# A change to a kernel

A Trainium2 kernel in raw Bass. Each change is traced through the code before it is run; then its result is given, and at the end why.

## The kernel

This version passes the check below. Parts that the changes do not touch are left out, as marked.

~~~python
import numpy as np
import concourse.bass as bass
from concourse import mybir
from contextlib import ExitStack
F32, F16, I32 = mybir.dt.float32, mybir.dt.float16, mybir.dt.int32
ALU = mybir.AluOpType
ACT = mybir.ActivationFunctionType
AX = mybir.AxisListType
P = 128
NODES, EDGES = 3125, 103125
BLOCKS = -(-NODES // P)
NPAD = BLOCKS * P
WIN = 20
RWIN = 19
TILES = -(-EDGES // P)
# ... lines 16 to 22 stand in the diff
F16_TOP = 60000.0
SCALE = 16.0
PAIR_SCALE0 = 1024.0
PAIR_TOP = 30000.0
EPS = 1e-5
PAIRS = EDGE_TILES // GT // 2
SLOT_TILES = 7
SLOTS = SLOT_TILES * P
CAP = 32
SPARE_AT, LAST_AT = 24 * CAP, 25 * CAP
PIECES = 3
SPARE_PAD = 1
ACROSS = 20
FIVE = 5
LANES = FIVE * 25
FIVES = -(-PAIRS // FIVE)
SPREAD = [(q, q * ACROSS, min(PAIRS, (q + 1) * ACROSS)) for q in range(-(-PAIRS // ACROSS))]
TAIL_AT = 4630
KEY_AT = 400
class Tally:
    def __init__(self, sem):
        self.sem, self.n, self.loop = sem, 0, None
    def inc(self, ins):
        ins.then_inc(self.sem, 1)
        self.n += 1
        return ins
    def enter(self, i, per):
        self.loop = (i, per, self.n)
    def leave(self, iterations):
        i, per, n0 = self.loop
        assert self.n - n0 == per, (self.n - n0, per)
        self.n, self.loop = n0 + per * iterations, None
    def now(self):
        return self.n if self.loop is None else self.loop[0] * self.loop[1] + self.n
    def link(self, eng, ins):
        self.inc(ins)
        eng.wait_ge(self.sem, self.now())
        return ins
class Prog:
    def __init__(self, nc, ctx, dram):
# ... lines 63 to 66 left out
        self.h16 = sb("h16", [P, BLOCKS, 2, HID], F16)
        self.work = sb("work", [P, 4 * 5 * HID], F32)
        self.wts = sb("wts", [P, 2, HID], F32)
        self.rows = sb("rows", [P, 3, HID], F32)
        self.ident = sb("ident", [P, P], F32)
        self.cols = sb("cols", [P, 4, BLOCKS], F32)
# ... lines 73 to 75 left out
        self.csig = sb("csig", [P, BLOCKS], F32)
        self.psum = ctx.enter_context(nc.psum_tensor("psum", [P, 8, 512], F32))
        self.n_sem, self.live = 0, []
        self.at = 0
    def sem(self, name):
# ... lines 81 to 86 stand in the diff
        self.nc.all_engine_barrier()
        self.live = []
    def carve(self, start=None):
        if start is not None:
            self.at = start
        whole = self.arena[:, :].bitcast(F32)
        def piece(words, dt=F32, parts=P):
            a = whole[0:parts, self.at:self.at + words]
            self.at += words
            assert self.at <= BLOCKS * NPAD // 2, self.at
            return a if dt == F32 else a.bitcast(dt)
        return piece
class Bodies:
    def __init__(self):
        self.of = {}
    def sync(self, f):
        self.of["sync"] = f
    def gpsimd(self, f):
        self.of["gpsimd"] = f
    def scalar(self, f):
        self.of["scalar"] = f
    def vector(self, f):
        self.of["vector"] = f
    def tensor(self, f):
        self.of["tensor"] = f
def run(p, fast, general=None):
    def body(name):
        def both(e):
# ... lines 115 to 119 left out
            asked = e.value_load(p.flag[0:1, 0:1], min_val=0, max_val=1)
# ... lines 121 to 128 left out
        at = dict(sync=block.sync, gpsimd=block.gpsimd, scalar=block.scalar, vector=block.vector, tensor=block.tensor)
# ... lines 130 to 133 left out
class Serial:
    def __init__(self, p, steps, iterations):
        self.steps, self.iterations = steps, iterations
        self.done, self.dma, self.passed = p.sem("steps"), p.sem("gathered"), p.sem("passed")
    def body(self, e, me):
# ... lines 139 to 154 left out
def held(eng, sem, value, passed):
    eng.wait_ge(sem, value)
    eng.sem_inc(passed)
def bcast(ap, parts, at, n):
    return ap.rearrange("p (n o) -> p n o", o=1).to_broadcast([parts, n, at])
def prepare(p, t):
    nc, d = p.nc, p.d
    s_ld, s_io, s_ps = p.sem("loaded"), p.sem("iota"), p.sem("summed")
    s_sq = p.sem("sqrt")
    block = Bodies()
# ... lines 165 to 176 left out
    def _(e):
        big = dict(allow_small_or_imprecise_dtypes=True)
        e.iota(t.iota_f, [[1, REL * WIN]], base=0, channel_multiplier=0, **big).then_inc(s_io, 1)
        e.iota(t.iota_h, [[1, SLOTS]], base=0, channel_multiplier=0, **big).then_inc(s_io, 1)
        e.memset(p.ident[:, :], 0.0).then_inc(s_io, 1)
        e.wait_ge(s_io, 3)
        e.affine_select(out=p.ident[:, :], in_=p.ident[:, :], compare_op=ALU.not_equal, fill=1.0,
                        base=0, pattern=[[-1, P]], channel_multiplier=1).then_inc(s_io, 1)
# ... lines 185 to 206 left out
        groups = TILES // GT + 1
# ... lines 208 to 230 left out
    def _(e):
        e.wait_ge(s_ld, 13 * 16)
        e.wait_ge(s_sq, 1)
        e.activation(t.sig[:, 0:3], t.sig[:, 0:3], ACT.Exp, scale=-1.0).then_inc(s_sq, 1)
    @block.tensor
    def _(e):
        e.wait_ge(s_sq, 1)
        e.matmul(p.psum[0:1, 0, 0:8], t.ones[:, 0:1], t.bad[:, :], start=True, stop=True).then_inc(s_ps, 1)
# ... lines 239 to 247 left out
    def _(e):
        big = dict(allow_small_or_imprecise_dtypes=True)
        e.iota(t.gen_iota, [[1, GW]], base=0, channel_multiplier=0, **big).then_inc(s_go, 1)
        e.iota(t.gen_starts, [[GW, NW]], base=0, channel_multiplier=0, **big).then_inc(s_go, 1)
def count_relations_general(p, t):
    s_go = p.sem("constants")
    block = Bodies()
# ... lines 255 to 259 left out
        at = t.cnt[:, k * GW:(k + 1) * GW]
# ... lines 261 to 264 left out
    s_z = p.sem("zeroed")
    @block.vector
    def _(e):
        e.wait_ge(s_go, 2)
        e.memset(t.cnt, 0.0).then_inc(s_z, 1)
        e.wait_ge(s_z, 1)
        loop.body(e, "vector")
    @block.tensor
    def _(e):
        loop.body(e, "tensor")
    return block
def edge_weights_general(p, t):
    nc, d = p.nc, p.d
    s_dg, s_sq, s_st = p.sem("degrees"), p.sem("root"), p.sem("stored")
    block = Bodies()
# ... lines 280 to 294 left out
    def _(e):
        store_weights(e, p, t, s_dg, s_st)
    @block.vector
    def _(e):
        v = Tally(p.sem("tail"))
        loop.body(e, "vector")
        finish_weights(e, v, p, t, s_dg, s_sq)
    @block.scalar
    def _(e):
        root_of_degree(e, t, s_dg, s_sq)
    @block.tensor
    def _(e):
        sum_degrees(e, p, t, s_dg)
        loop.body(e, "tensor")
# ... lines 309 to 317 left out
def finish_degrees(e, v, p, t, s_dg, s_sq):
    e.wait_ge(s_dg, 1)
    v.link(e, e.tensor_scalar(t.deg, p.psum[:, 7, 0:BLOCKS], 1.0, None, ALU.add))
    e.sem_inc(s_dg)
    e.wait_ge(s_sq, 1)
    inverse_root(v, e, t.degr, t.deg, t.degt)
    for k, f in ((1, SCALE), (3, 1 / SCALE)):
        v.inc(e.tensor_scalar(p.cols[:, k, :], t.degr, f, None, ALU.mult))
    e.wait_ge(v.sem, v.n)
def root_of_degree(e, t, s_dg, s_sq):
    e.wait_ge(s_dg, 2)
    e.activation(t.degr, t.deg, ACT.Sqrt).then_inc(s_sq, 1)
def sum_degrees(e, p, t, s_dg):
    for b in range(BLOCKS):
# ... lines 332 to 439 stand in the diff
    v.link(e, e.tensor_tensor(tmp, out, out, ALU.mult))
    v.link(e, e.tensor_tensor(tmp, tmp, value, ALU.mult))
    v.link(e, e.tensor_scalar(tmp, tmp, -0.5, 1.5, ALU.mult, ALU.add))
    v.link(e, e.tensor_tensor(out, out, tmp, ALU.mult))
def moments(v, e, x, stats, mv, n, passed):
    for k in range(n):
        v.inc(e.bn_stats(stats[:, k, :], x[:, k, :]))
    held(e, v.sem, v.now(), passed)
# ... lines 448 to 467 stand in the diff
        e.wait_ge(s_v, 1)
        e.dma_start(t.x[0:NODES - whole, BLOCKS - 1, :], d["x"][whole:NODES, :]).then_inc(s_ld, 16)
        e.wait_ge(s_sq, 3)
        e.dma_start(d["x_pad"].rearrange("(b p) f -> p b f", p=P), t.x).then_inc(s_st, 16)
        e.dma_start(d["h16_0"].rearrange("(b p) h f -> p b (h f)", p=P),
                    t.h0[:, :, :, :].rearrange("p b h f -> p b (h f)")).then_inc(s_st, 16)
        e.wait_ge(s_st, 32)
    @block.vector
    def _(e):
# ... lines 477 to 479 left out
        moments(v, e, t.x, t.stats, t.mv, BLOCKS, p.sem("passed"))
        v.link(e, e.tensor_scalar(t.var, t.mv[:, :, 1], EPS, None, ALU.add))
        e.sem_inc(s_sq)
        e.wait_ge(s_sq, 2)
# ... lines 484 to 488 left out
        e.wait_ge(s_v, v.n)
        v.link(e, e.tensor_scalar(t.h0[:, :, 0, :], t.y, 0.0, None, ALU.max))
        v.link(e, e.scalar_tensor_tensor(t.h0[:, :, 1, :], t.y, 0.0, t.h0[:, :, 0, :], ALU.max, ALU.subtract))
        e.sem_inc(s_sq)
    @block.scalar
    def _(e):
# ... lines 495 to 501 stand in the diff
    t.y = c(BLOCKS * RF).rearrange("p (b f) -> p b f", b=BLOCKS)
    t.h0 = c(BLOCKS * RF, F16).rearrange("p (b h f) -> p b h f", b=BLOCKS, h=2)
    t.stats = c(BLOCKS * 6).rearrange("p (b s) -> p b s", b=BLOCKS)
# ... lines 505 to 510 stand in the diff
def adjacency_memory(p, t):
    h = p.h16[:, :, :, :].rearrange("p a b c -> p (a b c)").bitcast(F32)
    w = p.work[:, :]
    n = AT * BLOCKS * WIN // 2
    m = AT * P // 2
    t.slof, t.keyf = h[:, 0:TPAD], h[:, TPAD:2 * TPAD]
    at = 2 * TPAD
# ... lines 518 to 522 left out
    t.gbase = w[:, 0:GPAD].bitcast(I32)
# ... lines 524 to 526 left out
    rest = GPAD + n + 2 * m
    t.away = w[:, rest:rest + ASCAL * P // 2].bitcast(F16).rearrange("p (k n) -> p k n", k=ASCAL)
    rest += ASCAL * P // 2
    c = BLOCKS * WIN // 2
    t.counts = [h[:, at + k * c:at + (k + 1) * c] for k in range(2)] + [
        w[:, rest + k * c:rest + (k + 1) * c] for k in range(2)]
# ... lines 533 to 535 left out
    t.oh_s = [a.bitcast(F16).rearrange("p (k n) -> p k n", k=AT) for a in t.oh_s]
    t.counts = [a.bitcast(F16) for a in t.counts]
def build_adjacency(p, t):
    G = AT // GT
    ROUNDS = EDGE_TILES // AT
# ... lines 541 to 548 stand in the diff
    passed = p.sem("passed")
    block = Bodies()
    @block.sync
    def _(e):
        e.sem_inc(s_put, 16)
        with e.Fori(0, ROUNDS) as i:
            e.wait_ge(s_cv, i + 2)
            e.dma_start(d["pull"][bass.ds(i, 1)].rearrange("g p n -> p (g n)"), t.put).then_inc(s_put, 16)
        e.wait_ge(s_sk, ROUNDS + 2)
        e.dma_start(d["slot_keys"][:, :], t.keys_of_slots).then_inc(s_out, 16)
        e.wait_ge(s_put, 16 * ROUNDS + 16)
# ... lines 560 to 571 stand in the diff
        e.wait_ge(s_ad, v.n)
        n0 = v.n
        regs = [e.alloc_register(f"adj_base{k}") for k in range(2 * G)]
        e.sem_inc(s_st)
        e.sem_inc(s_cv)
        e.sem_inc(s_sk, 2)
        def keys(r, par):
            e.wait_ge(s_key, r * NKEY + 1)
            e.wait_ge(s_src, r + 1)
            e.tensor_copy(t.stage[:, par, :, :], t.columns[:, :, bass.ds(r * AT, AT)]).then_inc(s_st, 1)
            e.wait_ge(s_st, r + 2)
            e.wait_ge(s_mm, r * G + 1)
            for k in range(AT):
                e.tensor_scalar(t.oh_k[par][:, k, :], t.iota_h[:, 0:WIDE], t.stage[:, par, 1, k:k + 1], None,
                                ALU.is_equal).then_inc(s_key, 1)
# ... lines 587 to 606 left out
        def adds(r, par, before):
            for g in range(G):
                base = e.snap(regs[par * G + g], min_val=0, max_val=NODES - 1)
                e.wait_ge(s_ct, r * G + g + 2 * G + 1)
                at = adj[:, :, bass.ds(base, WIN)]
                e.tensor_tensor(at, t.counts[par * G + g].rearrange("p (b w) -> p b w", b=BLOCKS), at, ALU.add).then_inc(s_ad, 1)
                e.wait_ge(s_ad, before + g + 1)
# ... lines 614 to 639 left out
    def _(e):
        e.sem_inc(s_ct, 2 * G)
        e.sem_inc(s_src, 2)
        def sources(r, par):
# ... lines 644 to 691 left out
        def place(r, par):
            e.wait_ge(s_slot, r * GT + GT)
            e.wait_ge(s_sk, r + 1)
            for c0, c1, bank in ((0, 512, 4 + 2 * par), (512, SLOTS, 5 + 2 * par)):
                for k in range(GT):
                    m = e.matmul(p.psum[:, bank, 0:c1 - c0], t.oh_s[par][:, GT + k, :], t.oh_slot[k][:, c0:c1],
                                 start=(k == 0), stop=(k == GT - 1))
            m.then_inc(s_gm, 1)
# ... lines 700 to 722 left out
GB = 5
GROUPS = BLOCKS // GB
GN = GB * P
def general_gcn_memory(p):
    t = Bag()
    edges = edge_columns(p)
# ... lines 729 to 733 left out
    t.pick, t.halves, t.row = c(1, I32), c(HID, F16), c(HID)
# ... lines 735 to 762 left out
    block = Bodies()
    for name in layers[0].of:
        def body(e, name=name):
            for layer in layers:
                layer.of[name](e)
        block.of[name] = body
    return block
def gcn_layer(p, l, fast, before):
# ... lines 771 to 773 left out
    KH = fin // P
# ... lines 775 to 777 left out
    work = p.work[:, :]
# ... lines 779 to 787 left out
    stats = ln[:, 0:6 * GB].rearrange("p (b s) -> p b s", b=GB)
    mv = ln[:, 30:40].rearrange("p (b s) -> p b s", b=GB)
    var, rstd, tmp, cs, ds = ln[:, 40:45], ln[:, 45:50], ln[:, 50:55], ln[:, 55:60], ln[:, 60:65]
    spare = ln[:, 65:66]
    csig = p.csig[:, :]
    bank = p.psum[:, :, :].rearrange("p a b -> p (a b)")
    s_w, s_tb, s_pr, s_wm, s_v, s_a, s_vq, s_st, s_x = (p.sem(n) for n in (
        "weights", "tables", "products", "weighted", "node_ops", "scalar_ops", "asked", "stored", "x"))
    s_hi, s_z = p.sem("high_halves"), p.sem("sums_out")
    s_next = [] if last else [p.sem("next_inputs") for _ in range(GROUPS - 1)]
    s_in = (before.inputs if before else [p.sem("inputs") for _ in range(GROUPS - 1)]) + [p.sem("last_input")]
    passed = p.sem("passed")
    NA = 1 if last else 3
    PARTS = (0, 2), (2, GB)
# ... lines 802 to 807 left out
        loop, s_go = general_aggregate(p, t, l, KH), p.sem("constants")
    block = Bodies()
# ... lines 810 to 1053 left out
    t.root, t.bias = c(RF), c(1)
# ... lines 1055 to 1064 left out
    parts, done = [], None
    for stage in range(4):
        part, done = relation_setup(p, t) if stage == 0 else relation_layer_general(p, t, stage - 1, done)
        parts.append(part)
    block = Bodies()
    for name in parts[0].of:
        def body(e, name=name):
            for part in parts:
                part.of[name](e)
        block.of[name] = body
# ... lines 1075 to 1079 left out
    block = Bodies()
# ... lines 1081 to 1093 left out
    def _(e):
        big = dict(allow_small_or_imprecise_dtypes=True)
        e.iota(t.iota, [[1, REL]], base=0, channel_multiplier=0, **big).then_inc(s_io, 1)
        e.iota(t.gen_iota, [[1, GW]], base=0, channel_multiplier=0, **big).then_inc(s_io, 1)
        e.iota(t.gen_starts, [[GW, NW]], base=0, channel_multiplier=0, **big).then_inc(s_io, 1)
    @block.vector
    def _(e):
        e.wait_ge(s_ld, 4 * 16)
        e.tensor_copy(t.gen_types, t.rels).then_inc(s_ev, 1)
        e.tensor_copy(t.gen_to, t.dsti).then_inc(s_ev, 1)
        for g in range(7):
            n = min(4, BLOCKS - 4 * g)
            e.wait_ge(s_tr, g + 1)
            e.tensor_copy(t.ht[:, g * 512:g * 512 + n * P], p.psum[:, g, 0:n * P]).then_inc(s_ev, 1)
    @block.tensor
    def _(e):
        e.wait_ge(s_r, 16)
        for b in range(BLOCKS):
            m = e.transpose(p.psum[:, b // 4, (b % 4) * P:(b % 4 + 1) * P], t.hrows[:, b, :], p.ident[:, :])
            if b % 4 == 3 or b == BLOCKS - 1:
                m.then_inc(s_tr, 1)
# ... lines 1115 to 1137 left out
        at = t.acc[:, k * GW:(k + 1) * GW]
# ... lines 1139 to 1142 left out
def relation_layer_general(p, t, l, before):
# ... lines 1144 to 1148 left out
    block = Bodies()
# ... lines 1150 to 1159 left out
        to = d["out"] if last else d[f"rows_{l + 1}"]
        parts = [(g, 4 * g, min(BLOCKS, 4 * g + 4)) for g in range(7)]
        whole = BLOCKS - 1 if last else BLOCKS
# ... lines 1163 to 1172 left out
    def _(e):
        e.wait_ge(before, 1)
        loop.body(e, "gpsimd")
    @block.vector
    def _(e):
# ... lines 1178 to 1189 left out
        for g in range(7):
            n = min(4, BLOCKS - 4 * g)
            e.wait_ge(s_fr, g + 2)
            part = p.psum[:, g, 0:n * P].rearrange("p (b f) -> p b f", b=n)
# ... lines 1194 to 1216 left out
def slot_memory(p, t):
# ... lines 1218 to 1220 left out
    at = TAIL_AT + n
    half = SLOTS // 2
    w = p.work[:, :]
    free = t.work_used
# ... lines 1225 to 1227 left out
    keys = (PAIRS * SLOT_TILES + 1) // 2
# ... lines 1229 to 1235 left out
def rank_memory(p, t):
# ... lines 1237 to 1240 left out
    t.place, t.base, t.over, t.tmp = (c(PAIRS * GT) for _ in range(4))
    t.code, t.bits, t.first = (c(PAIRS * GT, I32) for _ in range(3))
    t.start, t.piece = c(PAIRS * GT), c(PAIRS * GT)
    t.lower, t.every, t.none, t.raised = (c(P // 2, F16) for _ in range(4))
    def lanes(words, dt=F32):
# ... lines 1246 to 1255 left out
    t.wrong, t.wrong16, t.high = lanes(2), lanes(1, F16)[:, 0:1], lanes(1)
    t.blocks_i = c(PIECES * FIVES, I32)[0:FIVE]
    return t
def slots(p, t):
    nc, d = p.nc, p.d
# ... lines 1261 to 1267 stand in the diff
    def grid(a):
        return a.rearrange("p (g k) -> p g k", k=GT)
    def flat(a):
        return a.rearrange("p g b -> p (g b)")
    counted = p.psum[0:LANES, 6, 0:FIVES]
    before = p.psum[0:LANES, 6, 32:32 + FIVES]
# ... lines 1274 to 1277 left out
    def _(e):
        e.sem_inc(s_asked)
        e.wait_ge(s_bk, 1)
        e.dma_start(d["spare"][0:1, SPARE_PAD:].rearrange("o (c j s) -> (o j) c s", j=FIVE, s=PIECES),
                    t.blocks_i.rearrange("p (c s) -> p c s", s=PIECES)).then_inc(s_st, 16)
        e.wait_ge(s_st, 16)
    @block.gpsimd
    def _(e):
        ones = ((t.lower, 1.0), (t.every, 1.0), (t.none, 0.0), (t.raised, 512.0), (t.below, 1.0), (t.until, 1.0), (t.member, 1.0))
        for tile, value in ones:
            e.memset(tile, value).then_inc(s_io, 1)
# ... lines 1289 to 1297 left out
        e.wait_ge(s_io, 11)
        for tile in (t.below, t.until):
            v = tile.rearrange("p (j b) -> p j b", b=BLOCKS)
            e.affine_select(out=v, in_=v, compare_op=ALU.is_ge, fill=0.0, base=0, pattern=[[-BLOCKS, FIVE], [0, BLOCKS]],
# ... lines 1302 to 1307 stand in the diff
        iota = t.iota_f[:, 0:BLOCKS].rearrange("p (o b) -> p o b", o=1).to_broadcast([P, PAIRS, BLOCKS])
        for k in range(GT):
            e.tensor_tensor(t.ohb[:, k], bcast(odd(t.shif)[:, :, k], P, BLOCKS, PAIRS), iota, ALU.is_equal).then_inc(s_oh, 1)
        v.inc(e.tensor_copy(t.ident16, p.ident[0:LANES, 0:LANES]))
        v.inc(e.tensor_scalar(grid(t.base), odd(t.shif), BLOCKS - 1.5, float(CAP), ALU.is_gt, ALU.mult))
# ... lines 1313 to 1315 left out
        e.wait_ge(s_ct, 1)
# ... lines 1317 to 1326 left out
        for q, g0, g1 in SPREAD:
# ... lines 1328 to 1343 left out
        for q, g0, g1 in SPREAD:
# ... lines 1345 to 1377 left out
    def _(e):
# ... lines 1379 to 1381 left out
        for c in range(FIVES):
            g0, g1 = c * FIVE, min(PAIRS, (c + 1) * FIVE)
# ... lines 1384 to 1388 left out
        for to, tri in ((before, t.below), (upto, t.until)):
# ... lines 1390 to 1392 left out
        at = 0
        for q, g0, g1 in SPREAD:
# ... lines 1395 to 1397 left out
            for k in range(GT):
                if at >= 6:
                    e.wait_ge(s_used, at - 5)
                to = p.psum[:, at % 6, 0:n]
# ... lines 1402 to 1412 left out
NG = EDGE_TILES // GT
KEYS = REL * RWIN
BATCH = 8
HALF = BATCH // 2
TURN = 2 * BATCH
TP = TURN // 2
TURNS = NG // TURN
REST = NG - TURNS * TURN
RP = REST // 2
NB = 2 * TURNS + 2
G_AHEAD = 4
CHUNKS = [(c, 4 * c, min(BLOCKS, 4 * c + 4)) for c in range(7)]
TURN_BANK = (0, 1, 3, 4, 5)
# ... lines 1426 to 1429 left out
PARTS = HALF
# ... lines 1431 to 1435 left out
    t.rows = c(NPAD).rearrange("p (b f) -> p b f", b=BLOCKS)
    t.ht, t.acc = c(NPAD), c(NPAD)
    t.wr = c(REL * RF).rearrange("p (r o) -> p r o", r=REL)
    t.root, t.bias = c(RF), c(1)
# ... lines 1440 to 1442 left out
    t.pick, t.keys, t.skeys = c(TP * GT, I32), c(TP * GT), c(TP * SLOT_TILES)
    t.gbase = c(GPAD, I32)
# ... lines 1445 to 1454 left out
    t.winv = [p.work[:, q * KEYS * BATCH:(q + 1) * KEYS * BATCH].rearrange("p (g n) -> p g n", g=BATCH) for q in range(2)]
    return t
def relations(p, t):
    d = p.d
    s_ix, s_ky, s_io, s_r0, s_p0, s_x1, s_on, s_tb, s_sb = (p.sem(n) for n in (
        "sources", "keys", "iota", "rows", "pairs", "x1", "ones", "slot_keys", "spare"))
    s_w = p.sem("weights")
    s_wi = [p.sem(f"inverses{k}") for k in range(TP)]
    s_got = [p.sem(f"gathered{k}") for k in range(TP)]
    s_pl = [p.sem(f"pulled{k}") for k in range(G_AHEAD)]
    s_pk, s_oh, s_mm, s_ev, s_ot, s_ad = (p.sem(n) for n in ("picked", "onehots", "sums", "means", "outputs", "added"))
    s_ga, s_gv = p.sem("slots_filled"), p.sem("slots_taken")
    s_tr, s_ht, s_hi, s_lo, s_so = (p.sem(n) for n in ("turned", "columns", "high", "rows_ready", "stored"))
    s_rt, s_rv, s_ab, s_bd, s_sc = (p.sem(n) for n in ("root", "root_added", "absolute", "bounds", "scales"))
    passed = p.sem("passed")
    block = Bodies()
# ... lines 1471 to 1475 left out
    def _(e):
        e.dma_start(t.skey, d["slot_keys"][:, :]).then_inc(s_tb, 16)
        e.dma_start(t.idx, d["src_pt"][:, 0:EDGE_TILES]).then_inc(s_ix, 16)
        e.dma_start(t.key, d["key_pt"][:, 0:EDGE_TILES]).then_inc(s_ky, 16)
        e.dma_start(t.rows, d["rows_0"].rearrange("(b p) f -> p b f", p=P)).then_inc(s_r0, 16)
        e.dma_start(t.pairs, d["pair_0"].rearrange("(b p) h f -> p b (h f)", p=P)).then_inc(s_p0, 16)
        e.dma_start(t.gbase, d["gbase"].partition_broadcast(P)).then_inc(s_ky, 16)
        e.dma_start(t.spare[0:1, SPARE_PAD:], d["spare"][:, SPARE_PAD:SPARE_PAD + PIECES * PAIRS]).then_inc(s_sb, 16)
        def weights(l):
# ... lines 1485 to 1499 stand in the diff
        e.dma_start(t.rows, d["x1"].rearrange("(b p) f -> p b f", p=P)).then_inc(s_x1, 16)
# ... lines 1501 to 1522 stand in the diff
                e.wait_ge(s_ot, l * NB + NB)
                weights(l + 1)
            to = d["out"] if last else d[f"pair_{l + 1}"]
            for c, b0, b1 in CHUNKS:
                e.wait_ge(s_lo, 7 * l + c + 1)
# ... lines 1528 to 1530 left out
                elif b1 < BLOCKS:
                    e.dma_start(to[b0 * P:b1 * P, :].rearrange("(b p) f -> p b f", p=P),
                                t.rows[:, b0:b1, :]).then_inc(s_so, 16)
                else:
                    e.dma_start(to[b0 * P:NODES, :], t.rows[0:NODES - b0 * P, b0, :]).then_inc(s_so, 16)
# ... lines 1536 to 1564 left out
    def _(e):
        regs = [e.alloc_register(f"spare{k}") for k in range(TP * PIECES)]
        e.sem_inc(s_mm, MM0)
        e.wait_ge(s_r0, 16)
        for c, b0, b1 in CHUNKS:
            bank = TURN_BANK[c % 5]
# ... lines 1571 to 1575 left out
        def root(l):
# ... lines 1577 to 1592 left out
        for l in range(3):
            last = l == 2
            def quad(turn, j, c):
                at = turn * TP + (l * PAIRS + j)
                slot = j % G_AHEAD
# ... lines 1598 to 1779 left out
    def _(e):
        v = Tally(p.sem("scaling"))
        regs = [e.alloc_register(f"out_base{k}") for k in range(BATCH)]
# ... lines 1783 to 1790 left out
        def onehots(j):
            for k in range(GT):
                e.tensor_scalar(t.oh[:, j % 2, k, :], t.iota[:, 0:KEYS], t.keys[:, j * GT + k:j * GT + k + 1], None,
                                ALU.is_equal).then_inc(s_oh, 1)
            for c in range(SLOT_TILES):
                at = j * SLOT_TILES + c
                e.tensor_scalar(t.soh[:, j % 2, c, :], t.iota[:, 0:KEYS], t.skeys[:, at:at + 1], None,
                                ALU.is_equal).then_inc(s_oh, 1)
        def mean(l, turn, k):
            h = k // BATCH
            e.wait_ge(s_mm, turn * TURN + (MM0 + l * NG + k + 1))
# ... lines 1802 to 1813 stand in the diff
                    e.wait_ge(s_mm, turn * TURN + (MM0 + l * NG + 2 * j))
                    onehots((j + 1) % TP)
                mean(l, turn, 2 * j)
                if h and j % HALF == HALF - 1:
                    adds(l, turn, h - 1, BATCH)
                mean(l, turn, 2 * j + 1)
        def adds(l, turn, h, groups):
            first = turn * TURN + (l * NG + h * BATCH)
            where = turn * TURN + h * BATCH
            e.load(regs[0:groups], t.gbase[0:1, bass.ds(where, groups)])
            for k in range(groups):
                base = e.snap(regs[k], min_val=0, max_val=NODES - 1)
                to = t.acc[:, bass.ds(base, RWIN)]
# ... lines 1827 to 1841 left out
        for l in range(3):
# ... lines 1843 to 1859 left out
            for c, b0, b1 in CHUNKS:
                part = p.psum[:, TURN_BANK[c % 5], 0:(b1 - b0) * P].rearrange("p (b f) -> p b f", f=RF)
                e.wait_ge(s_tr, 7 * (l + 1) + c + 1)
                if last:
                    e.tensor_tensor(t.rows[:, b0:b1, :], part, t.rows[:, b0:b1, :], ALU.add).then_inc(s_lo, 1)
                else:
                    e.wait_ge(s_hi, 7 * l + c + 1)
                    e.scalar_tensor_tensor(t.pairs[:, b0:b1, RF:], part, t.scale[:, l + 1:l + 2], t.pairs[:, b0:b1, 0:RF],
                                           ALU.mult, ALU.subtract).then_inc(s_lo, 1)
            if not last:
                e.wait_ge(s_pk, PICKS * (l + 1) + 3)
                onehots(0)
    return block
# ... lines 1873 to 1888 stand in the diff
    outside(p, t)
    slot_memory(p, t)
    c = p.carve(0)
    t.typf, t.dstf, t.shif, t.dloc, t.wgt = (c(TPAD) for _ in range(5))
    t.src, t.dst, t.typ, t.shi, t.slo = (c(TPAD, I32) for _ in range(5))
    t.gbf, t.gdiff = c(GPAD), c(GPAD)
# ... lines 1895 to 1916 stand in the diff
        make(f"h16_{l}", (NPAD, 2, RF if l == 0 else HID), F16)
    for l in range(3):
        make(f"rows_{l}", (NPAD, RF), F32)
        make(f"pair_{l}", (NPAD, 2, RF), F16)
# ... lines 1921 to 1923 left out
def build(nc, dram):
    with ExitStack() as ctx:
        p = Prog(nc, ctx, dram)
        scratch(nc, dram)
        t = edge_columns(p)
# ... lines 1929 to 1936 stand in the diff
_F32 = ["x", "g0", "g1", "g2", "beta0", "beta1", "beta2", "b0", "b1", "b2", "b3", "a0", "a1", "a2",
        "W0", "W1", "W2", "W3"]
def kernel(**inputs):
    import concourse.bacc as bacc
# ... lines 1941 to 1949 left out
    spread = np.arange(TPAD * P, dtype=np.int32) * P % NODES
    src, dst, typ = tiles(inputs["src"], spread), tiles(inputs["dst"], -1), tiles(inputs["edge_type_16"], 0)
    for name, a in (("src", src), ("dst", dst), ("typ", typ)):
        given[name + "_pt"] = np.ascontiguousarray(a.reshape(TPAD, P).T)
    gbase = dst[::GT * P].copy()
# ... lines 1955 to 1963 left out
~~~

## The check

Each version is built for the chip and then run in the instruction-level simulator with its race detector on. The run must end, and the outputs must be finite and agree with the reference within bounds. A version can fail by a data race, a semaphore race, a deadlock, NaN or inf, wrong values, a read of memory that it has not written, or a refusal by the build. The simulator fills memory that was never written with NaN and refuses most reads of bytes that still belong to an earlier tile. The race detector takes semaphore waits and drains, with what follows from them, as order. Queue order serves between TensorE's matmuls and transposes, except in the row-tile case below; on another engine it does not order a compute instruction's write after an earlier compute instruction's read, whatever the distance. It also counts as data races, when nothing orders them, two engines on one PSUM bank and 32-partition quadrant, reads included; two matmuls from different row tiles of one tiling mode into one bank and quadrant; and two Pool instructions in which different Q7 cores both read or both write the same 16 partitions, the cores being counted from each operand's start partition. A wait on an engine's compute instruction covers its earlier compute instructions. Most reads of SBUF or PSUM bytes last written under another tensor's name are refused, padding included.

## Change 1, to the kernel above

~~~diff
--- before.py
+++ after.py
@@ -16,7 +16,6 @@
 GT = 4
 TPAD = 816
 GPAD = TPAD // GT
-CHUNK = 48
 EDGE_TILES = 808
 LAST = EDGES - (TILES - 1) * P
 IN_F, HID, REL, RF = 128, 256, 16, 128
@@ -81,6 +80,10 @@
         self.n_sem += 1
         handle = self.nc.alloc_semaphore(f"{name}_{self.n_sem}")
         self.live.append(handle)
+        return handle
+    def lasting(self, name):
+        handle = self.sem(name)
+        self.live.remove(handle)
         return handle
     def end_stage(self):
         self.nc.clear_and_free_semaphores(self.live)
@@ -332,108 +335,88 @@
         m = e.matmul(p.psum[:, 7, b:b + 1], t.cnt[:, b * P:(b + 1) * P], t.ones[0:32, 0:1], start=True, stop=True)
     m.then_inc(s_dg, 1)
 def count_relations(p, t):
-    nc = p.nc
-    G = CHUNK // GT
-    ROUNDS = TPAD // CHUNK
-    s_oh, s_cp, s_mm, s_ad = (p.sem(n) for n in ("onehots", "copied", "counted", "added"))
-    passed = p.sem("passed")
+    d = p.d
+    G = 4
+    NG = EDGE_TILES // GT
+    ROUNDS = -(-NG // G)
+    HALF_AT = 25
+    PER_BANK = 6
+    WIDE = G * RWIN
+    LOAD = 12
+    PARTS = (0, HALF_AT * GT), (HALF_AT * GT, ROUNDS * GT)
+    whole = (BLOCKS - 1) * P
+    s_16, s_hot, s_rest, s_mm, s_ad, s_tail, s_x = (p.sem(n) for n in (
+        "halves", "hot", "rest", "counted", "added", "tail", "x"))
     block = Bodies()
+    def spread(a):
+        return a.rearrange("p (g m k) -> p m g k", g=G, k=GT)
+    def edges(a):
+        return a.rearrange("p (m g k) -> p m g k", g=G, k=GT)
+    def place(m):
+        return m % (8 * PER_BANK) // PER_BANK, m % PER_BANK * WIDE
+    @block.sync
+    def _(e):
+        e.dma_start(t.x[:, 0:BLOCKS - 1, :], d["x"][0:whole, :].rearrange("(b p) f -> p b f", p=P)).then_inc(s_x, 16)
+        e.wait_ge(s_tail, 1)
+        e.dma_start(t.x[0:NODES - whole, BLOCKS - 1, :], d["x"][whole:NODES, :]).then_inc(s_x, 16)
+        e.wait_ge(s_x, 32)
+    @block.gpsimd
+    def _(e):
+        e.memset(t.x[:, BLOCKS - 1, :], 0.0).then_inc(s_tail, 1)
     @block.vector
     def _(e):
-        v = Tally(s_ad)
-        regs = [e.alloc_register(f"cnt_base{k}") for k in range(G)]
-        def onehots(r):
-            e.tensor_tensor(t.all_r[:, bass.ds(r * CHUNK * 32, CHUNK * 32)].rearrange("p (t r) -> p t r", r=32),
-                            t.iota_f[:, 0:32].rearrange("p (o r) -> p o r", o=1).to_broadcast([P, CHUNK, 32]),
-                            bcast(t.typf[:, bass.ds(r * CHUNK, CHUNK)], P, 32, CHUNK), ALU.is_equal).then_inc(s_oh, 1)
-            e.tensor_tensor(t.all_c[:, bass.ds(r * CHUNK * WIN, CHUNK * WIN)].rearrange("p (t w) -> p t w", w=WIN),
-                            t.iota_f[:, 0:WIN].rearrange("p (o r) -> p o r", o=1).to_broadcast([P, CHUNK, WIN]),
-                            bcast(t.dloc[:, bass.ds(r * CHUNK, CHUNK)], P, WIN, CHUNK), ALU.is_equal).then_inc(s_oh, 1)
-        def adds(r, par):
-            e.load(regs, t.gbase[0:1, bass.ds(r * G, G)])
-            e.wait_ge(s_mm, r + 3)
+        regs = [[e.alloc_register(f"cnt_base{q}_{k}") for k in range(LOAD)] for q in range(2)]
+        e.tensor_copy(spread(t.typ16), edges(t.typf)).then_inc(s_16, 1)
+        e.tensor_copy(spread(t.dloc16), edges(t.dloc)).then_inc(s_16, 1)
+        typ, dloc = (a.rearrange("p (g n) -> p g n", g=G) for a in (t.typ16, t.dloc16))
+        e.load(regs[0], t.gbase[0:1, 0:LOAD])
+        e.wait_ge(s_16, 2)
+        for a, z in PARTS:
+            for r in range(REL):
+                e.tensor_scalar(t.hot_r[:, :, r, a:z], typ[:, :, a:z], float(r), None, ALU.is_equal)
+            for w in range(RWIN):
+                one = e.tensor_scalar(t.hot_c[:, :, w, a:z], dloc[:, :, a:z], float(w), None, ALU.is_equal)
+            one.then_inc(s_hot, 1)
+        for n in range(NG):
+            if n % LOAD == 0 and n + LOAD < NG:
+                more = min(LOAD, NG - n - LOAD)
+                e.load(regs[n // LOAD % 2 ^ 1][0:more], t.gbase[0:1, n + LOAD:n + LOAD + more])
+            m, q = n // G, n % G
+            bank, at = place(m)
+            base = e.snap(regs[n // LOAD % 2][n % LOAD], min_val=0, max_val=NODES - 1)
+            to = t.quarters[32 * q:32 * q + REL, bass.ds(base, RWIN)]
+            if q == 0:
+                e.wait_ge(s_mm, min(ROUNDS, (m // PER_BANK + 1) * PER_BANK))
+            if n >= G:
+                e.wait_ge(s_ad, n - G + 1)
+            e.tensor_tensor(to, to, p.psum[32 * q:32 * q + REL, bank, at + q * RWIN:at + (q + 1) * RWIN],
+                            ALU.add).then_inc(s_ad, 1)
+    @block.scalar
+    def _(e):
+        e.wait_ge(s_16, 1)
+        typ = t.typ16.rearrange("p (g o n) -> p g o n", g=G, o=1)
+        for a, z in PARTS:
             for g in range(G):
-                base = e.snap(regs[g], min_val=0, max_val=NODES - 1)
-                at = t.cnt[:, bass.ds(base, WIN)]
-                v.link(e, e.tensor_tensor(at, at, p.psum[0:32, par, g * WIN:(g + 1) * WIN], ALU.add))
-        onehots(0)
-        e.sem_inc(s_ad, 2 * G - 1)
-        v.n = 2 * G - 1
-        v.link(e, e.memset(t.cnt, 0.0))
-        with e.Fori(0, ROUNDS // 2) as i:
-            v.enter(i, 2 * G)
-            for par in range(2):
-                onehots(i * 2 + par + 1)
-                adds(i * 2 + par, par)
-            v.leave(ROUNDS // 2)
-        adds(ROUNDS - 1, 0)
-    @block.scalar
-    def _(e):
-        def copy(r, par):
-            held(e, s_oh, r * 2 + 2, passed)
-            held(e, s_mm, r + 1, passed)
-            e.activation(t.now_r[par], t.all_r[:, bass.ds(r * CHUNK * 32, CHUNK * 32)], ACT.Copy).then_inc(s_cp, 1)
-            e.activation(t.now_c[par], t.all_c[:, bass.ds(r * CHUNK * WIN, CHUNK * WIN)], ACT.Copy).then_inc(s_cp, 1)
-        with e.Fori(0, ROUNDS // 2) as i:
-            for par in range(2):
-                copy(i * 2 + par, par)
-        copy(ROUNDS - 1, 0)
+                e.activation(t.hot_r[:, g, REL:, a:z], typ[:, g, :, a:z].to_broadcast([P, 32 - REL, z - a]),
+                             ACT.Copy).then_inc(s_rest, 1)
     @block.tensor
     def _(e):
-        e.sem_inc(s_mm, 2)
-        def count(r, par):
-            e.wait_ge(s_cp, r * 2 + 2)
-            e.wait_ge(s_ad, r * G + G)
-            for k in range(CHUNK):
-                g = k // GT
-                m = e.matmul(p.psum[0:32, par, g * WIN:(g + 1) * WIN], t.now_r[par][:, k * 32:(k + 1) * 32],
-                             t.now_c[par][:, k * WIN:(k + 1) * WIN], start=(k % GT == 0), stop=(k % GT == GT - 1))
-            m.then_inc(s_mm, 1)
-        with e.Fori(0, ROUNDS // 2) as i:
-            for par in range(2):
-                count(i * 2 + par, par)
-        count(ROUNDS - 1, 0)
-    return block
-def window_weights(p, t):
-    nc, d = p.nc, p.d
-    NG = EDGE_TILES // GT
-    LOAD = 8
-    s_dg, s_sq, s_st, s_inv, s_key, s_win, s_seen = (p.sem(n) for n in (
-        "degrees", "root", "stored", "inverse", "keys", "windows", "copied"))
-    block = Bodies()
-    @block.sync
-    def _(e):
-        e.wait_ge(s_key, 1)
-        e.dma_start(d["key_pt"][:, :], t.wgt).then_inc(s_st, 16)
-        e.wait_ge(s_win, NG)
-        e.dma_start(d["winv"].rearrange("g r w -> r g w"), t.windows).then_inc(s_st, 16)
-        e.wait_ge(s_st, 32)
-    def copies(e, regs, first, copy):
-        for g0 in range(first, NG, 2 * LOAD):
-            n = min(LOAD, NG - g0)
-            e.load(regs[0:n], t.gbase[0:1, g0:g0 + n])
-            for k in range(n):
-                base = e.snap(regs[k], min_val=0, max_val=NODES - 1)
-                copy(t.windows[:, g0 + k, :], t.inverse[:, bass.ds(base, RWIN)]).then_inc(s_win, 1)
-    @block.vector
-    def _(e):
-        v = Tally(s_seen)
-        regs = [e.alloc_register(f"win_v{k}") for k in range(LOAD)]
-        e.scalar_tensor_tensor(t.wgt, t.typf, float(RWIN), t.dloc, ALU.mult, ALU.add).then_inc(s_key, 1)
-        v.link(e, e.tensor_scalar(t.inverse, t.cnt[0:REL, :], 1.0, None, ALU.max))
-        e.reciprocal(t.inverse, t.inverse).then_inc(s_inv, 1)
-        e.wait_ge(s_inv, 1)
-        copies(e, regs, 0, e.tensor_copy)
-        finish_degrees(e, v, p, t, s_dg, s_sq)
-    @block.scalar
-    def _(e):
-        regs = [e.alloc_register(f"win_a{k}") for k in range(LOAD)]
-        e.wait_ge(s_inv, 1)
-        copies(e, regs, LOAD, lambda out, at: e.activation(out, at, ACT.Copy))
-        root_of_degree(e, t, s_dg, s_sq)
-    @block.tensor
-    def _(e):
-        sum_degrees(e, p, t, s_dg)
+        e.wait_ge(s_hot, 1)
+        e.wait_ge(s_rest, G)
+        for m in range(ROUNDS):
+            n = min(G, NG - m * G)
+            bank, at = place(m)
+            if m == HALF_AT:
+                e.wait_ge(s_hot, 2)
+                e.wait_ge(s_rest, 2 * G)
+            if m >= 8 * PER_BANK:
+                e.wait_ge(s_ad, PER_BANK * G)
+            for k in range(GT):
+                x = e.matmul(p.psum[0:n * 32, bank, at:at + n * RWIN],
+                             t.hot_r[:, 0:n, :, m * GT + k].rearrange("p g r -> p (g r)"),
+                             t.hot_c[:, 0:n, :, m * GT + k].rearrange("p g w -> p (g w)"),
+                             start=(k == 0), stop=(k == GT - 1))
+            x.then_inc(s_mm, 1)
     return block
 def inverse_root(v, e, out, value, tmp):
     v.link(e, e.reciprocal(out, out))
@@ -448,20 +431,99 @@
     for k in range(n):
         v.inc(e.bn_aggr(mv[:, k, :], stats[:, k, :]))
     e.wait_ge(v.sem, v.now())
-ZEROED = 16
+NORM_TO = 9
+EARLY_FROM = 18
 def zero_adjacency(e, p, b0, b1):
     return e.memset(p.arena[:, b0 * NPAD:b1 * NPAD].bitcast(F32), 0.0)
-def first_norm(p, t, fast):
-    nc, d = p.nc, p.d
+def inverses_and_norm(p, t, n):
+    d = p.d
+    s_v, s_sel, s_key, s_dg, s_sq, s_x = (p.sem(k) for k in ("norm", "choice", "keys", "degrees", "roots", "x_stored"))
+    s_inv, s_y, s_hi, s_lo = (p.sem(k) for k in ("inverse", "scaled", "high", "low"))
+    s_z = p.sem("zeroed")
+    p.saved = p.lasting("saved")
+    p.saves = 16 * (2 + GROUPS)
+    block = Bodies()
+    counts = p.psum[:, 7, 0:BLOCKS * (REL + 1)].rearrange("p (b r) -> p b r", b=BLOCKS)
+    @block.sync
+    def _(e):
+        e.dma_start(d["x_pad"].rearrange("(b p) f -> p b f", p=P), t.x).then_inc(s_x, 16)
+        e.wait_ge(s_key, 1)
+        e.dma_start(d["key_pt"][:, :], t.wgt).then_inc(p.saved, 16)
+        e.wait_ge(s_inv, 2)
+        e.dma_start(d["inverse"].rearrange("(b p) r -> p b r", p=P), n.inverse).then_inc(p.saved, 16)
+        for q in range(GROUPS):
+            e.wait_ge(s_lo, q + 1)
+            e.dma_start(d["h16_0"][q * GN:q * GN + GN].rearrange("(b p) h f -> p b (h f)", p=P),
+                        n.h0[:, q * GB:q * GB + GB].rearrange("p b h f -> p b (h f)")).then_inc(p.saved, 16)
+        e.wait_ge(s_x, 16)
+    @block.gpsimd
+    def _(e):
+        e.wait_ge(s_key, 1)
+        for b in (0, 1) + tuple(range(NORM_TO, EARLY_FROM)):
+            zero_adjacency(e, p, b, b + 1).then_inc(s_z, 1)
+        e.wait_ge(s_z, 2 + EARLY_FROM - NORM_TO)
+    @block.vector
+    def _(e):
+        v = Tally(s_v)
+        e.memset(n.choice[:, REL:REL + 1], 1.0).then_inc(s_sel, 1)
+        e.tensor_reduce(n.choice[:, 0:REL], p.ident[:, :].rearrange("p (q r) -> p r q", q=4)[:, 0:REL, :], AX.X,
+                        ALU.add).then_inc(s_sel, 1)
+        e.scalar_tensor_tensor(t.wgt, t.typf, float(RWIN), t.dloc, ALU.mult, ALU.add).then_inc(s_key, 1)
+        moments(v, e, t.x, n.stats, n.mv, BLOCKS, p.sem("passed"))
+        v.inc(e.tensor_scalar(n.value[:, BLOCKS:], n.mv[:, :, 1], EPS, None, ALU.add))
+        e.wait_ge(s_dg, 1)
+        v.link(e, e.tensor_scalar(n.value[:, 0:BLOCKS], counts[:, :, REL], 1.0, None, ALU.add))
+        e.sem_inc(s_sq)
+        e.tensor_scalar(n.inverse, counts[:, :, 0:REL], 1.0, None, ALU.max).then_inc(s_inv, 1)
+        e.wait_ge(s_inv, 1)
+        e.reciprocal(n.inverse, n.inverse).then_inc(s_inv, 1)
+        e.wait_ge(s_sq, 2)
+        inverse_root(v, e, n.root, n.value, n.tmp)
+        for k, f in ((1, SCALE), (3, 1 / SCALE)):
+            v.inc(e.tensor_scalar(p.cols[:, k, :], n.root[:, 0:BLOCKS], f, None, ALU.mult))
+        e.wait_ge(v.sem, v.n)
+        v.link(e, e.tensor_tensor(n.root[:, BLOCKS:], n.root[:, BLOCKS:], p.cols[:, 1, :], ALU.mult))
+        e.wait_ge(s_x, 16)
+        for b in range(BLOCKS):
+            e.tensor_scalar(t.x[:, b, :], t.x[:, b, :], n.mv[:, b, 0:1], n.root[:, BLOCKS + b:BLOCKS + b + 1],
+                            ALU.subtract, ALU.mult).then_inc(s_y, 1)
+        for q in range(GROUPS):
+            a, z = q * GB, (q + 1) * GB
+            e.wait_ge(s_y, z)
+            e.wait_ge(s_hi, q + 1)
+            e.scalar_tensor_tensor(n.h0[:, a:z, 1, :], t.x[:, a:z, :], 0.0, n.h0[:, a:z, 0, :], ALU.max,
+                                   ALU.subtract).then_inc(s_lo, 1)
+        e.wait_ge(s_lo, GROUPS)
+    @block.scalar
+    def _(e):
+        e.wait_ge(s_sq, 1)
+        e.activation(n.root, n.value, ACT.Sqrt).then_inc(s_sq, 1)
+        for q in range(GROUPS):
+            a, z = q * GB, (q + 1) * GB
+            e.wait_ge(s_y, z)
+            e.activation(n.h0[:, a:z, 0, :], t.x[:, a:z, :], ACT.Relu).then_inc(s_hi, 1)
+    @block.tensor
+    def _(e):
+        e.wait_ge(s_sel, 2)
+        for b in range(BLOCKS):
+            m = e.matmul(counts[:, b, :], t.quarters[:, b * P:(b + 1) * P], n.choice, start=True, stop=True)
+        m.then_inc(s_dg, 1)
+    return block
+def weights_and_norm_general(p, t):
+    parts = edge_weights_general(p, t), first_norm_general(p, general_norm_memory(p))
+    block = Bodies()
+    for name in ("sync", "vector", "scalar", "tensor"):
+        def body(e, name=name):
+            for part in parts:
+                if name in part.of:
+                    part.of[name](e)
+        block.of[name] = body
+    return block
+def first_norm_general(p, t):
+    d = p.d
     s_ld, s_v, s_sq, s_st = p.sem("x"), p.sem("norm"), p.sem("roots"), p.sem("stored")
     whole = (BLOCKS - 1) * P
     block = Bodies()
-    if fast:
-        @block.gpsimd
-        def _(e):
-            s_z = p.sem("zeroed")
-            zero_adjacency(e, p, 0, ZEROED).then_inc(s_z, 1)
-            e.wait_ge(s_z, 1)
     @block.sync
     def _(e):
         e.dma_start(t.x[:, 0:BLOCKS - 1, :], d["x"][0:whole, :].rearrange("(b p) f -> p b f", p=P)).then_inc(s_ld, 16)
@@ -495,7 +557,7 @@
         e.wait_ge(s_sq, 1)
         e.activation(t.rstd, t.var, ACT.Sqrt).then_inc(s_sq, 1)
     return block
-def norm_memory(p):
+def general_norm_memory(p):
     t = Bag()
     c = p.carve(26000)
     t.x = c(BLOCKS * RF).rearrange("p (b f) -> p b f", b=BLOCKS)
@@ -505,6 +567,17 @@
     t.mv = c(BLOCKS * 2).rearrange("p (b s) -> p b s", b=BLOCKS)
     t.var, t.rstd, t.tmp = c(BLOCKS), c(BLOCKS), c(BLOCKS)
     return t
+def norm_memory(p, t):
+    n = Bag()
+    c = p.carve(t.free)
+    n.h0 = c(BLOCKS * RF, F16).rearrange("p (b h f) -> p b h f", b=BLOCKS, h=2)
+    n.stats = c(BLOCKS * 6).rearrange("p (b s) -> p b s", b=BLOCKS)
+    n.mv = c(BLOCKS * 2).rearrange("p (b s) -> p b s", b=BLOCKS)
+    n.value, n.root, n.tmp = c(2 * BLOCKS), c(2 * BLOCKS), c(2 * BLOCKS)
+    n.choice = c(REL + 1)
+    n.inverse = c(BLOCKS * REL).rearrange("p (b r) -> p b r", b=BLOCKS)
+    assert p.at <= NORM_TO * NPAD // 2, p.at
+    return n
 AT = 8
 ASCAL = 7
 NKEY = AT + AT - ASCAL
@@ -541,8 +614,9 @@
     WIDE = BLOCKS * WIN
     d = p.d
     adj = p.arena[:, :].rearrange("p (b n) -> p b n", b=BLOCKS)
-    s_z, s_src, s_key, s_mm, s_ct, s_ad, s_st, s_df = (p.sem(n) for n in (
-        "zeroed", "sources", "keys", "outer", "counts", "added", "staged", "away"))
+    p.live.append(p.saved)
+    s_go, s_z, s_src, s_key, s_mm, s_ct, s_ad, s_st, s_df = (p.sem(n) for n in (
+        "saves_landed", "zeroed", "sources", "keys", "outer", "counts", "added", "staged", "away"))
     s_s2, s_slot, s_gm, s_gv, s_cv, s_km, s_sk, s_put, s_out = (p.sem(n) for n in (
         "slots_staged", "slots", "placed", "placed_taken", "ones_kept", "slot_keys", "slot_keys_kept", "pull_stored",
         "keys_stored"))
@@ -560,12 +634,15 @@
         e.wait_ge(s_out, 16)
     @block.gpsimd
     def _(e):
-        zero_adjacency(e, p, ZEROED, ZEROED + 3).then_inc(s_z, 1)
+        e.wait_ge(p.saved, p.saves)
+        e.sem_inc(s_go)
+        zero_adjacency(e, p, 2, 5).then_inc(s_z, 1)
     @block.vector
     def _(e):
         v = Tally(s_ad)
         v.inc(e.memset(t.ones_h, 1.0))
-        zero_adjacency(e, p, ZEROED + 3, BLOCKS).then_inc(s_z, 1)
+        e.wait_ge(s_go, 1)
+        zero_adjacency(e, p, 5, NORM_TO).then_inc(s_z, 1)
         e.wait_ge(s_z, 2)
         for b in range(BLOCKS):
             v.inc(e.tensor_copy(adj[:, b, b * P:(b + 1) * P], p.ident[:, :]))
@@ -1261,7 +1338,7 @@
     s_io, s_oh, s_ct, s_ex, s_up, s_dg, s_rk, s_used = (p.sem(n) for n in (
         "constants", "blocks", "counted", "extras", "summed_up", "spread", "ranked", "used"))
     s_un, s_tb, s_wr, s_fl, s_bk, s_st = (p.sem(n) for n in ("under", "table", "wrong", "flags", "blocks_out", "stored"))
-    s_asked = p.sem("asked")
+    s_asked, s_clear = p.sem("asked"), p.sem("cleared")
     block = Bodies()
     def odd(a):
         return a[:, 0:PAIRS * 2 * GT].rearrange("p (g two k) -> p g two k", two=2, k=GT)[:, :, 1, :]
@@ -1302,6 +1379,11 @@
                             channel_multiplier=1).then_inc(s_io, 1)
         e.affine_select(out=t.member, in_=t.member, compare_op=ALU.is_ge, fill=0.0, base=0, pattern=[[-BLOCKS, FIVE]],
                         channel_multiplier=1).then_inc(s_io, 1)
+        e.wait_ge(s_ct, 1)
+        e.memset(t.quarters, 0.0).then_inc(s_clear, 1)
+        for b in range(EARLY_FROM, BLOCKS):
+            zero_adjacency(e, p, b, b + 1).then_inc(s_clear, 1)
+        e.wait_ge(s_clear, 1 + BLOCKS - EARLY_FROM)
     @block.vector
     def _(e):
         v = Tally(p.sem("slots"))
@@ -1485,15 +1567,22 @@
             e.dma_start(t.wr, d["W"][l].rearrange("r f o -> f r o")).then_inc(s_w, 16)
             e.dma_start(t.root, d["root"][l]).then_inc(s_w, 16)
             e.dma_start(t.bias, d["bias"][l].rearrange("(o b) -> o b", b=1)).then_inc(s_w, 16)
-        def inverses(j, rows):
+        bases = [e.alloc_register(f"inverse_base{k}") for k in range(TURN)]
+        def windows_of(first, groups):
+            e.load(bases[0:groups], t.gbase[0:1, first])
+        def inverses(j):
             at = 2 * j % BATCH
-            e.dma_start(t.winv[j // HALF][:, at:at + 2, :], d["winv"][rows].rearrange("g r w -> g (r w)")
-                        .partition_broadcast(P)).then_inc(s_wi[j], 16)
+            for g in range(2):
+                base = e.snap(bases[2 * j + g], min_val=0, max_val=NODES - 1)
+                e.dma_start(t.winv[j // HALF][:, at + g, :], d["inverse"][bass.ds(base, RWIN), :].rearrange("n r -> (n r)")
+                            .partition_broadcast(P)).then_inc(s_wi[j], 16)
         def pull(slot, rows):
             e.dma_start(t.pull[:, slot, :], d["pull"][rows].rearrange("g p n -> p (g n)")).then_inc(s_pl[slot], 16)
         weights(0)
+        e.wait_ge(s_ky, 32)
+        windows_of(slice(0, TURN), TURN)
         for j in range(TP):
-            inverses(j, slice(2 * j, 2 * j + 2))
+            inverses(j)
         for j in range(G_AHEAD):
             pull(j, slice(j, j + 1))
         e.wait_ge(s_tr, 7)
@@ -1501,22 +1590,25 @@
         for l in range(3):
             last = l == 2
             with e.Fori(0, TURNS - 1) as i:
+                windows_of(bass.ds(i * TURN + TURN, TURN), TURN)
                 for j in range(TP):
                     e.wait_ge(s_ga, i * (TP * FILLS) + (l * PAIRS + j + 1) * FILLS)
                     pull(j % G_AHEAD, bass.ds(i * TP + (j + G_AHEAD), 1))
                     e.wait_ge(s_ev, i * TURN + (EV0 + l * NG + 2 * j + 2))
-                    inverses(j, bass.ds(i * TURN + (TURN + 2 * j), 2))
+                    inverses(j)
+            windows_of(slice(TURNS * TURN, NG), REST)
             for j in range(TP + RP - G_AHEAD):
                 n = (TURNS - 1) * TP + j
                 e.wait_ge(s_ga, (l * PAIRS + n + 1) * FILLS)
                 pull(j % G_AHEAD, slice(n + G_AHEAD, n + G_AHEAD + 1))
                 if n + TP < PAIRS:
                     e.wait_ge(s_ev, EV0 + l * NG + 2 * n + 2)
-                    inverses(j % TP, slice(2 * (n + TP), 2 * (n + TP) + 2))
+                    inverses(j % TP)
             if not last:
+                windows_of(slice(0, TURN), TURN)
                 for n in range(PAIRS - TP, PAIRS):
                     e.wait_ge(s_ev, EV0 + l * NG + 2 * n + 2)
-                    inverses(n % TP, slice(2 * (n % TP), 2 * (n % TP) + 2))
+                    inverses(n % TP)
                 e.wait_ge(s_ga, (l + 1) * PAIRS * FILLS)
                 for j in range(G_AHEAD):
                     pull(j, slice(j, j + 1))
@@ -1802,12 +1894,12 @@
             e.scalar_tensor_tensor(t.agg[h % 2][:, :, k % BATCH, :],
                                    p.psum[:, k % 2, 0:KEYS].rearrange("p (r w) -> p r w", r=REL),
                                    t.back[:, l:l + 1],
-                                   t.winv[h % 2][:, k % BATCH, :].rearrange("p (r w) -> p r w", r=REL),
+                                   t.winv[h % 2][:, k % BATCH, :].rearrange("p (w r) -> p r w", r=REL),
                                    ALU.mult, ALU.mult).then_inc(s_ev, 1)
         def means(l, turn, h, pairs, ahead):
             for j in range(h * HALF, h * HALF + pairs):
                 slot = j % TP
-                e.wait_ge(s_wi[slot], turn * 16 + 16 * (l * len(range(slot, PAIRS, TP)) + j // TP + 1))
+                e.wait_ge(s_wi[slot], turn * 32 + 32 * (l * len(range(slot, PAIRS, TP)) + j // TP + 1))
                 if j < ahead:
                     if (j + 1) % HALF == 0:
                         e.wait_ge(s_pk, turn * 6 + (PICKS * l + 3 * ((j + 1) // HALF) + 3))
@@ -1873,16 +1965,9 @@
 class Bag:
     pass
 def outside(p, t):
-    h = p.h16[:, :, :, :].rearrange("p a b c -> p (a b c)").bitcast(F32)
     t.cnt = p.work[0:32, GPAD:GPAD + NPAD]
-    at = 2 * TPAD + SLOTS // 2 + 4 * AT
-    def piece(words, parts=P):
-        nonlocal at
-        at += words
-        return h[0:parts, at - words:at]
-    t.now_r = [piece(CHUNK * 32 // 2).bitcast(F16) for _ in range(2)]
-    t.now_c = [piece(CHUNK * WIN // 2).bitcast(F16) for _ in range(2)]
-    assert at <= TAIL_AT, at
+    t.quarters = p.work[:, GPAD:GPAD + NPAD]
+    t.typ16, t.dloc16 = (p.work[:, GPAD + NPAD + k * TPAD // 2:GPAD + NPAD + (k + 1) * TPAD // 2].bitcast(F16) for k in range(2))
 def edge_columns(p):
     t = Bag()
     adjacency_memory(p, t)
@@ -1895,22 +1980,23 @@
     t.iota_f = c(REL * WIN)
     t.sig, t.red, t.bad, t.ones, t.deg = c(4), c(10), c(8), c(1), c(BLOCKS)
     t.degr, t.degt = c(BLOCKS), c(BLOCKS)
-    t.cnt4 = c(GT * NPAD // 2, F16).rearrange("p (k n) -> p k n", k=GT)
     t.gen_oh, t.gen_iota, t.gen_dst, t.gen_starts = c(GW), c(GW), c(NW), c(NW)
     t.gen_rel, t.gen_relt, t.gen_part, t.gen_sum = c(32), c(P, parts=32), c(NW), c(1)
     t.free = before = p.at
-    t.inverse = t.cnt4[0:REL].rearrange("p k n -> p (k n)").bitcast(F32)[:, 0:NPAD]
     t.gains = c(6 * HID).rearrange("p (k o) -> p k o", k=6)
     c = p.carve(before)
-    t.all_r, t.all_c = c(TPAD * 32 // 2, F16), c(TPAD * WIN // 2, F16)
-    t.windows = t.all_r[0:REL, :].bitcast(F32)[:, 0:EDGE_TILES // GT * RWIN].rearrange("p (g w) -> p g w", w=RWIN)
+    c = p.carve(5 * TPAD)
+    t.x = c(BLOCKS * RF).rearrange("p (b f) -> p b f", b=BLOCKS)
+    t.hot_r = c(32 * TPAD // 2, F16).rearrange("p (g r n) -> p g r n", g=4, r=32)
+    t.hot_c = c(RWIN * TPAD // 2, F16).rearrange("p (g w n) -> p g w n", g=4, w=RWIN)
+    assert p.at <= EARLY_FROM * NPAD // 2, p.at
     return t
 def scratch(nc, dram):
     def make(name, shape, dt):
         dram[name] = nc.dram_tensor(name, shape, dt).ap()
     make("w_pt", (P, TPAD), F32)
     make("key_pt", (P, TPAD), F32)
-    make("winv", (EDGE_TILES // GT, REL, RWIN), F32)
+    make("inverse", (NPAD, REL), F32)
     make("x_pad", (NPAD, RF), F32)
     make("x1", (NPAD, RF), F32)
     for l in range(4):
@@ -1929,8 +2015,7 @@
         run(p, prepare(p, t))
         run(p, slots(p, rank_memory(p, t)), Bodies())
         run(p, count_relations(p, t), count_relations_general(p, t))
-        run(p, window_weights(p, t), edge_weights_general(p, t))
-        run(p, first_norm(p, norm_memory(p), True), first_norm(p, norm_memory(p), False))
+        run(p, inverses_and_norm(p, t, norm_memory(p, t)), weights_and_norm_general(p, t))
         run(p, build_adjacency(p, t), Bodies())
         run(p, gcn_layers(p, True), gcn_layers(p, False))
         run(p, relations(p, pair_memory(p)), relations_general(p, relation_memory(p)))
~~~

### Trace

1. Hunks in order.
- `CHUNK` goes; `Prog.lasting` adds a semaphore that survives `end_stage`.
- `count_relations` is rewritten: one-hots in `t.hot_r`, `t.hot_c`, all eight PSUM banks through `place`, adds into `t.quarters`, load of `t.x`. `window_weights` goes.
- New `inverses_and_norm`: bank 7, `n.choice`, `n.inverse`, `n.h0`, `p.saved`, gpsimd zeroing of arena blocks 0, 1 and 9 to 17.
- The general path is merged; `norm_memory(p, t)` is carved from `t.free`.
- `build_adjacency` zeroes blocks 2 to 8 after `p.saved`.
- `slots`: gpsimd clears `t.quarters` and blocks 18 to 24.
- `relations`: `t.winv` comes from `d["inverse"]`, two DMAs per `s_wi`, layout `(w r)`.
- `outside`, `edge_columns`, `scratch`, `build`: new views, DRAM `inverse`, one stage fewer.

2. Arena in words. A block is 1600 words. `t.x` starts at `5 * TPAD` = 4080 and ends at 7280. `t.hot_r` runs to 20336 and `t.hot_c` to 28088, under the limit of 28800. `t.x` covers the five I32 columns (4080 to 8160), and `t.hot_r` covers `t.gbf` through `t.gen_sum`. For `t.free`: 8160 + 408 + 320 + 98 = 8986, plus 2·GW + 3·NW + 161. `norm_memory` adds 3967, giving 13114 + 2·GW + 3·NW against 14400. GW and NW are left out, so this assert stays open.

3. Vector, `count_relations`. NG = 202 and ROUNDS = 51. `typ16` holds [g=4][m=51][k=4] = 816 elements, and group 4m+g lands at row g, column 4m+k. `e.wait_ge(s_16, 2)` orders the copies before the one-hots. `s_hot` is raised by the last instruction of each part, which covers the earlier ones. Scalar writes rows `REL:` of `hot_r` after `s_16` ≥ 1, bytes disjoint from the vector rows 0 to 15. The `work` view ends at 204 + 3200 + 816 = 4220 of 5120 words.

4. Tensor operands. `hot_r[:, 0:n, :, col]` has r step 204 and g step 32·204, so `(g r)` merges into 128 columns of step 204. `hot_c` merges into 76 columns, since 19·204 is the g step. At m = 50, n = 2: 64 output partitions and 38 columns. Diagonal block q holds the counts of group 4m+q, which is what vector reads at `32 * q` and `at + q * RWIN`. Six rounds take 456 ≤ 512 columns. Groups in one bank run one after another, so a later `start` clears bits only of finished sums.

5. PSUM banks against vector reads.
- m = 0 to 5 write bank 0; vector at n = 0 waits `s_mm` ≥ 6, so the bank is complete.
- m = 25 is bank 4, and its reader waits for 30.
- m = 48 to 50 wrap to bank 0. Tensor waits `s_ad` ≥ 24, which is all adds n = 0 to 23 that read bank 0. Vector at n = 192 waits for min(51, 54) = 51.

Is there a cycle? The adds up to n = 23 need only `s_mm` ≥ 6, and `s_hot` = 2 is raised before any add. None forms.

6. Adds into `t.quarters`. Add n and add n−4 share a quadrant and can overlap in columns; `e.wait_ge(s_ad, n - G + 1)` waits for add n−4. The SBUF input and the output start on the same partition. Base + 19 ≤ 3143 < 3200. The register sets alternate, and the last load (n = 180, more = 10) serves n = 192 to 201. The zeroing is the `slots` memset, ended by `e.wait_ge(s_clear, 8)` and the stage barrier. The carve of `rank_memory` and the increments of `s_ct` are left out, so whether that memset and blocks 18 to 24 touch live bytes cannot be traced.

7. Load of `t.x`. The gpsimd memset of block 24 raises `s_tail`, and the tail DMA of 53 rows waits for it. `s_x` is awaited only at the full 32.

8. Counts in `inverses_and_norm`. `n.choice[p, r]` is 1 where p mod 32 = r, and column 16 is all ones. The matmul sums the four quadrants; rows 16 to 31 of each quadrant stay 0 because the adds touch only `REL` rows. The output takes 25·17 = 425 columns of bank 7. Vector reads it after `s_dg` ≥ 1, and scalar does not touch PSUM. `v.link` before `e.sem_inc(s_sq)` covers both halves of `n.value`. The in-place write of `t.x` follows `e.wait_ge(s_x, 16)`, the end of the `x_pad` store. The waits on `s_y`, `s_hi` and `s_lo` order the two halves of `n.h0` and their stores, and `n.h0` lies over `t.hot_r`, which is dead by then.

9. Gpsimd zeroing in the same stage. Blocks 0 and 1 are words 0 to 3200: `t.typf` (0 to 816), `t.dstf`, `t.shif` and `t.dloc` (2448 to 3264) up to 3200. Does it overrun a reader? The `scalar_tensor_tensor` reading `t.typf` and `t.dloc` raises `s_key`, and gpsimd waits for it. `t.wgt` (3264 to 4080) is in block 2, and blocks 9 to 17 start at 14400, above `n`. The DMA sources are untouched.

10. `p.saved`. It receives 1 + 1 + 5 DMAs = 112 = 16·(2 + 5) = `p.saves`, awaited only at the full count. Blocks 2 to 8 (3200 to 14400) hold `t.wgt`, `n.inverse` and `n.h0`. Gpsimd zeroes after its wait; vector zeroes after `s_go`, a sequencer increment that follows that wait. With blocks 0, 1, 9 to 17 and 18 to 24, all 25 are cleared. `t.slof`, `t.keyf` and `t.gbase` sit in `h16` and `work[0:204]`, outside the cleared bytes. What else `build_adjacency` reads is partly left out.

11. `relations`, sync. `e.wait_ge(s_ky, 32)` precedes the first load of `t.gbase`. TURNS = 12, REST = 10, RP = 5, PAIRS = 101.
- Loop trip i loads groups 16(i+1) onward; trip 10 loads 176 to 191.
- The tail loads 192 to 201 into `bases[0:10]`. With n = 88 + j, `n + TP < PAIRS` holds for j = 0 to 4, which use `bases[0..9]`.
- Next layer: n = 93 to 100 give slots 5, 6, 7, 0 to 4, each with `bases[2j+g]` of groups 0 to 15.

A window is 19 rows × 16 = 304 = KEYS contiguous elements in node-major order, matched by `"p (w r) -> p r w"`. Each `inverses(j)` adds 32, and the vector wait is 32 times the same count. The next pair on a slot is issued only after `s_ev` shows both means done, so no other increments can meet the wait.

12. Build. Vector allocates 24 registers at once against 12 before, and sync 16 with two snapped dynamic DMAs per slot; the Trainium skill does not say how many registers an engine has. These, the assert of step 2 and the hidden `rank_memory` carve are unresolved.

13. Weighing. No printed line shows an unordered pair, a miscounted wait or a wrong index. The riskiest new access is the zeroing of blocks 2 to 8 over DMA sources still in flight across a stage end, closed by `e.wait_ge(p.saved, p.saves)` and `e.wait_ge(s_go, 1)`. Next is the reuse of bank 0, closed by `e.wait_ge(s_ad, PER_BANK * G)`. The remaining risks are a build refusal over registers and a race with unprinted `slots` memory. The version is expected to pass.

Verdict before the run: it passes the check (chance of passing: 66 in 100).

### Result

The version passed the check. It also gave the right result on a Trainium2 chip.

## Why change 1 passed

A near version failed with a data race:

~~~text
PsumBankConflict: PSUM bank conflict (core 0): DVE READ(psum) and the earlier PE WRITE(psum) both use PSUM bank 0, partitions 0-31, and nothing orders them: the earlier instruction is PE instruction #200 and engine DVE is only synchronized with PE instructions through #180.
Prior Instruction I-3077 :  PE Matmult out=[dt.float32@psum_set+380:[[4096, 128], [1, 76]]] in=[dt.float16@arena_set+40695:[[80000, 128], [204, 76]], dt.float16@arena_set+14583:[[80000, 128], [204, 128]]] start_tensor_calc=False stop_tensor_calc=True tile_size=(128, 128) tile_position=(0, 0)  update:S[counted_26]++1
[cut]
~~~

From that version to this one:

~~~diff
--- before.py
+++ after.py
@@ -387,5 +387,5 @@
             to = t.quarters[32 * q:32 * q + REL, bass.ds(base, RWIN)]
             if q == 0:
-                e.wait_ge(s_mm, m + 1)
+                e.wait_ge(s_mm, min(ROUNDS, (m // PER_BANK + 1) * PER_BANK))
             if n >= G:
                 e.wait_ge(s_ad, n - G + 1)
@@ -411,5 +411,5 @@
                 e.wait_ge(s_rest, 2 * G)
             if m >= 8 * PER_BANK:
-                e.wait_ge(s_ad, (m - 8 * PER_BANK + 1) * G)
+                e.wait_ge(s_ad, PER_BANK * G)
             for k in range(GT):
                 x = e.matmul(p.psum[0:n * 32, bank, at:at + n * RWIN],
~~~

The tightest place is the PSUM packing in `count_relations`: `place(m)` puts `PER_BANK` = 6 rounds of 76 columns into one bank, so vector's adds could read a bank that TensorE is still writing. The rule, from the check and from the Trainium skill, "PSUM — Partial Sum Buffer": two engines on one bank and quadrant collide even on disjoint columns. `e.wait_ge(s_mm, min(ROUNDS, (m // PER_BANK + 1) * PER_BANK))` holds the reads until all rounds of that bank are done.

The near version waited for `m + 1`, so only through the reader's own round. The message fits: the earlier matmul writes `psum_set+380` = 5·76, with `stop_tensor_calc=True` and `counted_26`++1, 128 partitions wide, so round m = 5 (round 53 does not exist). The DVE is synchronized through #180 against #200, likely five rounds of four matmuls: the add n = 0 after `s_mm` ≥ 1.

The second hunk guards the wrap. With `(m - 8 * PER_BANK + 1) * G`, round 48 waits for 4 adds while adds n = 4 to 23 still read bank 0; `PER_BANK * G` = 24 covers them all. That fault is not run separately. The count of 24 is reachable, since those adds need only `s_mm` ≥ 6.

The trace in hindsight. Step 5 decided it: it traced `s_mm` ≥ 6, 30 and 51 and `s_ad` ≥ 24, the two lines the near version lacked. Step 13 ranked the bank reuse second and did not name the `s_mm` wait, the one the near version's message shows.

One statement of step 2 is false: `t.x` does not cover the five I32 columns (4080 to 8160). It ends at 7280, inside `t.shi` (6528 to 7344); `t.hot_r`, which starts there, covers the rest of `t.shi` and all of `t.slo`. The verdict does not rest on it.

The pass settles the open doubts: the `NORM_TO` assert of step 2, the `rank_memory` carve and `s_ct` of step 6, the register counts of step 12. Steps 2, 6 and 10 rested partly on left-out lines, and step 9's "above `n`" leaned on the assert then still open.

To carry over. When several matmul groups are packed into one PSUM bank on the same quadrants and TensorE does not wait for the reads between them, check that the reader's wait counts the last group of that bank, not its own, and that a wrap back to the bank waits for every read of it.
